# A change to a kernel

A Trainium2 kernel in raw Bass for eight cores. Each change is traced through the code before it is run; then its result is given, and at the end why.

## The inputs

The reference program's inputs, by name, type and shape, before any split over the cores:

~~~text
L0_attn_a_x: float32 [4, 512, 256]
L0_attn_a_qkv_w: float32 [16, 48]
L0_attn_a_conv_w0: float32 [8, 1, 3, 3]
L0_attn_a_conv_b0: float32 [8]
L0_attn_a_conv_w1: float32 [8, 1, 3, 3]
L0_attn_a_conv_b1: float32 [8]
L0_attn_a_proj_w: float32 [16, 16]
L0_attn_a_proj_b: float32 [16]
L0_attn_a_ln_w: float32 [16]
L0_attn_a_ln_b: float32 [16]
L0_attn_b_w_qkv: float32 [768, 256]
L0_attn_b_b_qkv: float32 [768]
L0_ffn_gate_W_packed: int32 [2048, 128]
L0_ffn_gate_scales: float32 [2048, 8]
L0_ffn_up_W_packed: int32 [2048, 128]
L0_ffn_up_scales: float32 [2048, 8]
L0_ffn_down_W_packed: int32 [256, 1024]
L0_ffn_down_scales: float32 [256, 64]
~~~

## The kernel

This version passes the check below. Parts that the changes do not touch are left out, as marked.

~~~python
from contextlib import ExitStack
import numpy as np
import concourse.bass as bass
from concourse import mybir
P = 128
CORES = 8
PAIR = 2
ROWS, D = 512, 256
RT = ROWS // P
OWN = ROWS // PAIR
QT = OWN // P
GRP = 32
OGRP = GRP // PAIR
KT = D // P
CH = 16
HCH = CH // 2
WIN = 8
HALVES = D // (WIN * CH)
WG = RT * HALVES
BLK = WIN * HCH
F = 2048
NCH = F // P
QB = 32
NH, HD = 16, 16
HG = P // HD
OW = 64
OUT = 2 * (HD + 1)
PR = 3
EPS = 1e-5
NEG = -1e30
X_EXP = 11
W_EXP = 12
I_EXP = -8
WB_EXP = 6
MAX_EXP = 8
MQK, MKQ = 2 * P, P // PAIR
C_ID = 0
C_MQK = C_ID + P
C_MKQ = C_MQK + MQK
C_COS = C_MKQ + MKQ
C_SIN = C_COS + ROWS
C_BOTH = C_SIN + ROWS
C_ALL = C_BOTH + OUT
QK_STRIP = {1: (0, 512), 0: (512, 256)}
KQ_STRIP = {0: (0, 256), 1: (256, 192), 3: (448, 64), 2: (512, 128)}
STRIPS = 640
PICKED = 4
MATRICES = ("gate", "up", "down")
QUARTERS = 4
PIECE = F // QUARTERS
PIECES = ((0, 0), (1, 0), (0, 1), (1, 1), (2, 0), (0, 2), (1, 2), (2, 1), (2, 2), (0, 3), (1, 3), (2, 3))
READY = {piece: n + 1 for n, piece in enumerate(PIECES)}
EARLY = 6
# ... lines 54 to 60 stand in the diff
a_qkv_ready a_qkv_out a_prod_dve a_prod_pool a_halved_dve a_halved_pool a_summed a_score_shifted a_exp_ready a_prob_ready a_xn_biased
a_branch_ready a_branch_t_ready a_branch_t_out a_second_t_out pb_wide_ready a_proj_ready
a_att_out a_sq_ready a_att_var a_weighted a_tok_ready a_stored0 a_stored1
gate_ready up_ready square_ready cubic_ready tanh_ready inter_ready inter_hi_ready inter_lo_ready
down_used down_finished f_done
b_weights_f32_in wb_hi_ready wb_lo_ready
b_qk_projected b_rope_sum b_rope_ready b_hi_ready b_lo_ready b_max_row_in
b_picked b_picked_out b_spilled0 b_spilled1 b_spilled2 b_spilled3 b_stacked0 b_stacked1 b_heads_set
b_v_ready b_v_out b_vhi_ready b_vlo_ready b_qk_ready b_max_taken b_max_scaled b_max_t_ready b_max_hi b_max_lo
b_max_in0 b_max_in1 b_kq_ready b_exp_ready b_phi_ready b_plo_ready b_plo_shared b_av_done
b_o_out b_o_t_ready
""".split()
LASTING = """
x_taken x_rows_in attn_b_weights_in a_back0 a_back1 codes_decoded weight_f32_ready weight_hi_ready weight_lo_ready x_out_stored
""".split() + [f"codes_in{n}" for n in range(len(PIECES))]
def program(nc, x, x_rows, a_qkv_blocks, a_shifted_blocks, a_proj_blocks, a_taps, a_conv_bias, a_proj_w, a_rows,
            b_qkv_t, b_bias_t, bv_row, ring_rows, head_picks, gate_words, gate_scale_t, up_words,
            up_scale_t, down_words, down_scale_t, consts, scratch, spill, out):
    f32, f16, bf16, i32 = mybir.dt.float32, mybir.dt.float16, mybir.dt.bfloat16, mybir.dt.int32
    ALU = mybir.AluOpType
    ACT = mybir.ActivationFunctionType
    AX = mybir.AxisListType
    ctx = ExitStack()
    with ctx:
        def sb(name, shape, dt=f32):
            return ctx.enter_context(nc.sbuf_tensor(name, shape, dt))
        s = {}
        for name in SIGNALS + LASTING:
            s[name] = ctx.enter_context(nc.semaphore(name))
        stage_signals = range(s[SIGNALS[0]].num, s[SIGNALS[-1]].num + 1)
        assert len(stage_signals) == len(SIGNALS)
        con = sb("con", [P, C_ALL])
        ident = con[:, C_ID:C_ID + P]
        cos_t = con[:, C_COS:C_COS + ROWS]
        sin_t = con[:, C_SIN:C_SIN + ROWS]
        both_parts = con[:, C_BOTH:C_BOTH + OUT]
        masks = sb("masks", [P, P + MQK + MKQ], bf16)
        eye_bf, mask_qk, mask_kq = masks[:, 0:P], masks[:, P:P + MQK], masks[:, P + MQK:P + MQK + MKQ]
        bd1 = sb("bd1", [P, 4, WIN, HCH])
        bd2 = sb("bd2", [P, 3 + 3, WIN, HCH])
        shifted = sb("shifted", [P, 3, WIN, HCH])
        bdp = sb("bdp", [P, WIN, CH])
        conv = sb("conv", [P, 2, 3, HCH])
        proj = sb("proj", [CH, CH])
        pb_wide = sb("pb_wide", [P, ROWS])
        conv_bias = sb("conv_bias", [CH, 1])
        conv_bias_wide = sb("conv_bias_wide", [CH, P])
        a_row = sb("a_row", [P, 3, CH])
        pb_, lw, lb = (a_row[:, n, :] for n in range(3))
        wb_hi = sb("wb_hi", [P, KT, 5, NH * HD], f16)
        wb_lo = sb("wb_lo", [P, KT, 5, NH * HD], f16)
        bqk = sb("bqk", [P, 2, 2, 2])
        picks = sb("picks", [P, PICKED, 2, 2, 4 * HD], f16)
        bv = sb("bv", [P, NH, HD])
        w_hi = [sb(f"w_hi{m}", [P, 2 * F], f16) for m in range(3)]
# ... lines 116 to 121 stand in the diff
        c_th = sb("c_th", [P, 1])
        c_dn = sb("c_dn", [P, 1])
        zeros = sb("zeros", [1, ROWS], f16)
        half_neg = sb("half_neg", [P, RT])
        row_memory = sb("row_memory", [P, 4 * RT * D])
        X, xn = (row_memory[:, n * RT * D:(n + 1) * RT * D].rearrange("p (j d) -> p j d", j=RT) for n in range(2))
        xh, xl = (row_memory[:, (6 + n) * ROWS:(7 + n) * ROWS].bitcast(f16).rearrange("p (k r) -> p k r", k=KT)
                  for n in range(2))
        stats = sb("stats", [P, RT, 6])
        mv = sb("mv", [P, RT, 2])
        veps = sb("veps", [P, RT])
        rstd = sb("rstd", [P, RT])
        PRODUCTS = 2 * WG * WIN * WIN * HCH
        CODES_AT = PRODUCTS
        QKV_AT = CODES_AT + 4 * F
        TEMPS_AT = QKV_AT + 2 * F
        arena = sb("arena", [P, TEMPS_AT + 3 * RT * D])
        arena_at = [0]
        def part(shape, dt=f32):
            n = int(np.prod(shape[1:]))
            size = n if dt in (f32, i32) else n // 2
            at = arena_at[0]
            arena_at[0] = at + size
            assert arena_at[0] <= TEMPS_AT + 3 * RT * D
            v = arena[0:shape[0], at:at + size]
            if dt != f32:
                v = v.bitcast(dt)
            names = "abcd"[:len(shape) - 1]
            if len(names) == 1:
                return v
            return v.rearrange(f"p ({' '.join(names)}) -> p {' '.join(names)}",
                               **{k: n for k, n in zip(names, shape[1:])})
        banks = ctx.enter_context(nc.psum_tensor("banks", [P, 8, 512], f32))
        def bank(i, n=1):
            return banks[:, i:i + n, :].rearrange("p a b -> p (a b)")
        def chain(eng, sem):
            count = [0]
            def link(ins):
                count[0] += 1
                ins.then_inc(sem, 1)
                eng.wait_ge(sem, count[0])
            return link
        def ln_gather(dve, link, tiles):
            for j in tiles:
                ins = nc.vector.bn_aggr(mv[:, j, :], stats[:, j, :])
            link(ins)
            here = slice(tiles[0], tiles[-1] + 1)
            nc.vector.tensor_scalar(veps[:, here], mv[:, here, 1], EPS, 2.0 ** (-2 * X_EXP), ALU.add, ALU.mult
                                    ).then_inc(s["var_ready"], 1)
        def ln_root(pool, tiles, n=0):
            pool.wait_ge(s["var_ready"], n + 1)
            here = slice(tiles[0], tiles[-1] + 1)
            nc.gpsimd.tensor_tensor(rstd[:, here], veps[:, here], half_neg[:, here], ALU.pow).then_inc(s["rstd_ready"], 1)
        def ln_apply(dve, src, tiles, n=0):
            dve.wait_ge(s["rstd_ready"], n + 1)
            for j in tiles:
                nc.vector.tensor_scalar(xn[:, j, :], src[:, j, :], mv[:, j, 0:1], rstd[:, j:j + 1],
                                        ALU.subtract, ALU.mult).then_inc(s["xn_ready"], 1)
        def keep_clock(o, count):
            for _ in range(count):
                nc.tensor.matmul(o, w_hi[0][:, F - P:F], w_hi[0][:, F - ROWS:F], start=True, stop=True)
        def turned_bank(n, kt):
            return bank((6, 4)[n] + kt)
        def transpose_rows(pe, columns, wait_products, parts):
            keep_clock(bank(0), wait_products)
            for n, tiles in enumerate(parts):
                for j in tiles:
                    pe.wait_ge(s["xn_ready"], j + 1)
                    for kt in range(KT):
                        ins = nc.tensor.transpose(turned_bank(n, kt)[:, j * P:(j + 1) * P], columns(xn[:, j, :], kt), ident)
                ins.then_inc(s["xt_ready"], 1)
                keep_clock(bank(0), 1)
        xna = sb("xna", [P, RT, D])
        a_back = xna
        a_stats = sb("a_stats", [P, RT, 6])
        a_mv = sb("a_mv", [P, RT, 2])
        a_veps = sb("a_veps", [P, RT])
# ... lines 199 to 252 left out
        def decode_codes(dve, link, n):
# ... lines 254 to 259 left out
            if n in VALUES_BY_POOL:
                nc.vector.tensor_scalar(sc, sc, rpow2[:, m:m + 1], None, ALU.mult)
# ... lines 262 to 264 left out
        def decode_values(eng, op, n):
# ... lines 266 to 272 left out
            for nib in range(2):
                if m < 2:
# ... lines 275 to 277 left out
                    for e in range(2):
                        if n in VALUES_BY_POOL:
                            ins = op.tensor_tensor(ov[:, e], v[:, e], g[:, e], ALU.mult)
                        else:
                            ins = op.scalar_tensor_tensor(ov[:, e], v[:, e], factor, g[:, e], ALU.mult, ALU.mult)
                else:
# ... lines 284 to 286 left out
                    if n in VALUES_BY_POOL:
                        ins = op.tensor_tensor(ov, v, g, ALU.mult)
                    else:
                        ins = op.scalar_tensor_tensor(ov, v, factor, g, ALU.mult, ALU.mult)
# ... lines 291 to 311 left out
        def products(eng, op, stage, mine, signal):
            br = stage % 2
            q, k, v = (window_view(qkv[br], br, w) for w in range(3))
            for g in mine:
# ... lines 316 to 327 left out
                op.tensor_tensor(prod[br][:, :, g].rearrange("p a (b c) -> p a b c", b=WIN), a, b, ALU.mult
# ... lines 329 to 336 left out
            p = prod[stage % 2][:, :, 2 * n:2 * n + 2]
            op.tensor_tensor(p[:, 0:HCH // 2], p[:, 0:HCH // 2], p[:, HCH // 2:], ALU.add).then_inc(s[signal], 1)
        def add_attention(dve, n):
            dve.wait_ge(s["x_rows_in"], 16)
            dve.wait_ge(s[f"a_back{n}"], 16 * QT)
            for j in range(n * QT, (n + 1) * QT):
                nc.vector.tensor_tensor(X[:, j], X[:, j], a_back[:, j], ALU.add).then_inc(s["x_taken"], 1)
        def prepare():
            with nc.Block() as block:
                @block.sync
                def _(sp):
                    def load_piece(n):
                        m, c2 = PIECES[n]
                        w, sc = ((gate_words, gate_scale_t), (up_words, up_scale_t), (down_words, down_scale_t))[m]
                        cols = slice(c2 * PIECE, (c2 + 1) * PIECE)
                        done = s[f"codes_in{n}"]
                        if m < 2:
                            sp.dma_start(words[m][:, cols], w[:, cols]).then_inc(done, 16)
                            sp.dma_start(scale[m][:, cols], sc[:, cols].unsqueeze(1).broadcast_to(
                                [D // QB, QB // 2, PIECE])).then_inc(done, 16)
                        else:
                            w_to, sc_to = codes_of(n)
                            for c in (2 * c2, 2 * c2 + 1):
                                sp.dma_start(sc_to[:, c % 2 * D:(c % 2 + 1) * D],
                                             sc[8 * c:8 * c + 8].unsqueeze(1).broadcast_to([8, QB // 2, D])
                                             ).then_inc(done, 16)
                            sp.dma_start(w_to.rearrange("p (c h) -> p c h", h=D),
                                         w.rearrange("(c p) h -> p c h", p=P)[:, 2 * c2:2 * c2 + 2]).then_inc(done, 16)
                    def attn_a(dst, src):
                        sp.dma_start(dst, src).then_inc(s["attn_a_weights_in"], 16)
                    for j in range(RT):
                        sp.dma_start(X[:, j], x[0, j * P:(j + 1) * P]).then_inc(s[f"a_x_in{j}"], 16)
                    sp.dma_start(con[:, 0:C_COS], consts[:, 0:C_COS]).then_inc(s["consts_in"], 16)
                    blocks = a_qkv_blocks.rearrange("p (b w t c) -> p b w t c", b=2, w=3, c=HCH)
                    attn_a(bd1[:, 0:3], blocks[:, 0])
                    attn_a(shifted[:].rearrange("p a b c -> p (a b c)"), a_shifted_blocks)
                    attn_a(conv[:].rearrange("p a b c -> p (a b c)"),
                           a_taps.unsqueeze(0).broadcast_to([P, 2 * 3 * HCH]))
                    attn_a(bd2[:, 0:3], blocks[:, 1])
                    attn_a(bdp[:].rearrange("p a b -> p (a b)"), a_proj_blocks)
                    attn_a(conv_bias[:], a_conv_bias)
                    attn_a(proj[:], a_proj_w)
                    attn_a(a_row[:].rearrange("p a b -> p (a b)"), a_rows.unsqueeze(0).broadcast_to([P, 3 * CH]))
                    for m, sc in enumerate((gate_scale_t, up_scale_t, down_scale_t)):
                        sp.dma_start(raw_scales[:, m, :], sc.rearrange("a (b n) -> (a b) n", n=P)
                                     ).then_inc(s["raw_scales_in"], 16)
                    for n, (m, c2) in enumerate(PIECES):
                        if m < 2 or c2 == 0:
                            load_piece(n)
                    sp.dma_start(con[:, C_COS:], consts[:, C_COS:]).then_inc(s["tables_in"], 16)
                    sp.dma_start(bqk[:].rearrange("p a b c -> p (a b c)"), b_bias_t
                                 ).then_inc(s["attn_b_weights_in"], 16)
                    sp.dma_start(picks[:].rearrange("p n w l m -> p (n w l m)"), head_picks
                                 ).then_inc(s["attn_b_weights_in"], 16)
                    sp.dma_start(bv[:].rearrange("p a b -> p (a b)"), bv_row.unsqueeze(0).broadcast_to([P, NH * HD])
                                 ).then_inc(s["attn_b_weights_in"], 16)
                    sp.wait_ge(s["a_xn_ready"], RT)
                    sp.dma_start(X, x_rows.rearrange("(j p) w -> p j w", p=P)).then_inc(s["x_rows_in"], 16)
                    sp.wait_ge(s["a_summed"], 4 * 4)
                    for n, (m, c2) in enumerate(PIECES):
                        if m == 2 and c2:
                            load_piece(n)
                    t4 = tok.rearrange("p (j c w) -> p j c w", j=RT, c=CH)
                    back = scratch.rearrange("c (q w) -> c q w", w=D)
                    for j in range(RT):
                        dst = scratch[:, j * P * CH:(j + 1) * P * CH].rearrange("c (p w) -> p c w", w=CH)
                        sp.wait_ge(s["a_tok_ready"], j + 1)
                        sp.dma_start(dst, t4[:, j]).then_inc(s[f"a_stored{j // QT}"], 16)
                    for o in range(PAIR):
                        sp.wait_ge(s[f"a_stored{o}"], 16 * QT)
                        for t in range(QT):
                            sp.dma_start(a_back[:, QT * o + t],
                                         back[t * CH // QT:(t + 1) * CH // QT, o * OGRP:(o + 1) * OGRP]
                                         ).then_inc(s[f"a_back{o}"], 16)
                    sp.wait_ge(s["x_rows_in"], 16)
                    sp.wait_ge(s["tables_in"], 16)
                    sp.wait_ge(s["attn_b_weights_in"], 16 * 3)
                @block.gpsimd
# ... lines 415 to 427 stand in the diff
                            if st == stage:
                                halve(pool, nc.gpsimd, stage, n, "a_halved_pool")
                    products_and_halves(0)
                    products_and_halves(1)
                    weight_lo(pool, 0)
                    pool.wait_ge(s["a_xt_ready"], 1)
                    xt3 = xna[:].rearrange("p j (t c) -> p (j t) c", c=CH)
                    nc.gpsimd.tensor_tensor(xt3, xt3, lb.unsqueeze(1).broadcast_to([P, RT * CH, CH]), ALU.add
                                            ).then_inc(s["a_xn_biased"], 1)
                    pool.wait_ge(s["a_prob_ready"], 1)
                    products_and_halves(2)
                    pool.wait_ge(s["a_prob_ready"], 2)
                    products_and_halves(3)
                    weight_lo(pool, 1)
                    decode_values(pool, nc.gpsimd, 2)
                    for m in range(2):
                        pool.wait_ge(s["a_att_out"], m + 1)
                        a3 = att[:, m * RT * D // 2:(m + 1) * RT * D // 2].rearrange("p (t c) -> p t c", c=CH)
                        nc.gpsimd.tensor_tensor(a3, a3, lw.unsqueeze(1).broadcast_to([P, RT * CH // 2, CH]), ALU.mult
                                                ).then_inc(s["a_weighted"], 1)
                    decode_values(pool, nc.gpsimd, EARLY - 3)
                    weight_lo(pool, 2)
                    weight_lo(pool, EARLY - 3)
                    weight_lo(pool, EARLY - 2)
                @block.scalar
                def _(act):
                    scale_a = float(HCH) ** -0.5
                    act.wait_ge(s["a_xt_ready"], 1)
                    for kt in range(KT):
                        nc.scalar.copy(xta[:, kt, :], bank(6 + kt)).then_inc(s["a_xt_out"], 1)
                    for kt in range(KT):
                        nc.scalar.copy(xtp[:, :, kt].rearrange("p a (i r) -> p a i r", r=4),
                                       bank(6 + kt).rearrange("p (i a r) -> p a i r", a=WIN, r=4)
                                       ).then_inc(s["a_xt_placed"], 1)
                    for n in range(WG):
                        br, m = divmod(n, 4)
                        act.wait_ge(s["a_qkv_ready"], n + 1)
                        nc.scalar.copy(qkv[br][:, 2 * m:2 * m + 2].rearrange("p a w b -> p (a w b)"), bank(n)
                                       ).then_inc(s["a_qkv_out"], 1)
                    weight_hi(act, 0)
                    for br in range(2):
                        act.wait_ge(s["a_score_shifted"], br + 1)
                        nc.scalar.activation(score[br][:], score[br][:], ACT.Exp, scale=scale_a
                                             ).then_inc(s["a_exp_ready"], 1)
                    for br in range(2):
                        act.wait_ge(s["a_summed"], 4 * (3 + br))
                        nc.scalar.copy(window_view(xbr[br], br), bank(2 + br).rearrange(
                            "p (g i c) -> p g i c", g=WG, c=HCH)).then_inc(s["a_branch_ready"], 1)
                        if br == 0:
                            weight_hi(act, 1)
                    act.wait_ge(s["a_branch_t_ready"], 1)
                    nc.scalar.copy(brt[0:BLK].rearrange("p a b -> p (a b)"), bank(4, 2)[0:BLK]
                                   ).then_inc(s["a_branch_t_out"], 1)
                    for m in range(2):
                        act.wait_ge(s["a_proj_ready"], m + 1)
                        h = slice(m * RT * D // 2, (m + 1) * RT * D // 2)
                        nc.scalar.activation(att2[:, h], bank(2 + m), ACT.Square).then_inc(s["a_sq_ready"], 1)
                        nc.scalar.copy(att[:, h], bank(2 + m)).then_inc(s["a_att_out"], 1)
                    weight_hi(act, 2)
                    weight_hi(act, EARLY - 3)
                    weight_hi(act, EARLY - 2)
                @block.tensor
                def _(pe):
                    pe.wait_ge(s["clock_words_set"], 1)
                    keep_clock(bank(0), 20)
                    pe.wait_ge(s["consts_in"], 16)
                    for j in range(RT):
                        pe.wait_ge(s["a_xn_ready"], j + 1)
                        for kt in range(KT):
                            ins = nc.tensor.transpose(bank(6 + kt)[:, j * P:(j + 1) * P],
                                                      xna[:, j, kt * P:(kt + 1) * P], ident)
                    ins.then_inc(s["a_xt_ready"], 1)
                    pe.wait_ge(s["conv_bias_ready"], 1)
# ... lines 501 to 506 stand in the diff
                    for j in range(RT):
                        for h in range(HALVES):
                            if j == 0:
                                pe.wait_ge(s["a_xt_out"], h + 1)
# ... lines 511 to 518 stand in the diff
                        for a in (2 * n, 2 * n + 1):
                            o = bank(4 + n)[:, (a % 2) * 4 * BLK:(a % 2 + 1) * 4 * BLK]
                            nc.tensor.matmul(o[:, 0:3 * BLK], rows[:, a, :], w2[:, 0:3 * BLK], start=True, stop=True)
                            taps = [t for t in range(3) if 0 <= a + t - 1 < WIN]
                            for t in taps:
                                ins = nc.tensor.matmul(o[:, 3 * BLK:4 * BLK], rows[:, a + t - 1, :],
                                                       w2[:, (3 + t) * BLK:(4 + t) * BLK],
                                                       start=t == taps[0], stop=t == taps[-1])
                        ins.then_inc(s["a_qkv_ready"], 1)
                    def sums(stage):
                        br = stage % 2
                        for n in range(4):
                            wait_products(pe, stage, n)
                            slices = HCH
                            for signal, mine in (("a_halved_dve", HALVED_BY_DVE), ("a_halved_pool", HALVED_BY_POOL)):
                                if (stage, n) in mine:
                                    pe.wait_ge(s[signal], mine.index((stage, n)) + 1)
                                    slices = HCH // 2
                            if n == 0 and stage < 2:
                                pe.wait_ge(s["a_qkv_out"], stage + 1)
                            o = bank(stage)[:, 2 * n * BLK:2 * (n + 1) * BLK]
                            for x_ in range(slices):
                                ins = nc.tensor.matmul(o, ident, prod[br][:, x_, 2 * n:2 * n + 2].rearrange(
                                    "p g b -> p (g b)"), start=x_ == 0, stop=stage < 2 and x_ == slices - 1)
                            if stage >= 2:
                                ins = nc.tensor.matmul(o.rearrange("p (g i c) -> p g i c", g=2, c=HCH), ident,
                                                       window_view(qkv[br], br, 3)[:, 2 * n:2 * n + 2],
                                                       start=False, stop=True)
                            ins.then_inc(s["a_summed"], 1)
                    for stage in range(4):
                        if stage >= 2:
                            keep_clock(bank(7), (12, 8)[stage - 2])
                        sums(stage)
                        if stage == 3:
                            pe.wait_ge(s["a_branch_ready"], 1)
                            for g in range(WG):
                                j, h = divmod(g, HALVES)
                                ins = nc.tensor.transpose(bank(4 + h)[0:BLK, j * P:(j + 1) * P],
                                                          xbr[0][:, g].rearrange("p a b -> p (a b)"), ident)
                            ins.then_inc(s["a_branch_t_ready"], 1)
                    pe.wait_ge(s["a_branch_ready"], 2)
                    for a in range(WIN):
                        ins = nc.tensor.matmul(bank(6, 2)[BLK:, a * P:(a + 1) * P],
                                               xbr[1][:, a].rearrange("p a b -> p (a b)"), ident,
                                               start=True, stop=True)
                    ins.then_inc(s["a_branch_t_ready"], 1)
                    pe.wait_ge(s["pb_wide_ready"], 1)
                    for m in range(2):
                        nc.tensor.matmul(bank(2 + m), ident, pb_wide[:], start=True, stop=False,
                                         skip_group_check=True)
                    pe.wait_ge(s["a_branch_t_out"], 1)
                    pe.wait_ge(s["a_second_t_out"], 1)
                    for j in range(RT):
                        for h in range(HALVES):
                            o = bank(2, 2)[:, (j * HALVES + h) * P:(j * HALVES + h + 1) * P]
                            ins = nc.tensor.matmul(o, brt[:, h, j * P:(j + 1) * P],
                                                   bdp[:].rearrange("p a b -> p (a b)"), start=False,
                                                   stop=j % 2 == 1 and h == HALVES - 1, skip_group_check=True)
                        if j % 2:
                            ins.then_inc(s["a_proj_ready"], 1)
                @block.vector
                def _(dve):
                    link = chain(dve, s["dve_chain"])
                    nc.vector.memset(w_hi[0][:, F - ROWS:F], 0.0).then_inc(s["clock_words_set"], 1)
                    for j in range(RT):
                        dve.wait_ge(s[f"a_x_in{j}"], 16)
                        ins = nc.vector.bn_stats(a_stats[:, j, :], X[:, j, :])
                    link(ins)
                    for j in range(RT):
                        ins = nc.vector.bn_aggr(a_mv[:, j, :], a_stats[:, j, :])
                    link(ins)
                    nc.vector.tensor_scalar(a_veps[:], a_mv[:, :, 1], EPS, None, ALU.add
                                            ).then_inc(s["a_var_ready"], 1)
                    dve.wait_ge(s["a_rstd_ready"], 1)
                    for j in range(RT):
                        nc.vector.tensor_scalar(xna[:, j, :], X[:, j, :], a_mv[:, j, 0:1],
                                                a_rstd[:, j:j + 1], ALU.subtract, ALU.mult
                                                ).then_inc(s["a_xn_ready"], 1)
                    dve.wait_ge(s["attn_a_weights_in"], 16 * 8)
                    for tap in range(3):
                        taps = [conv[:, br, tap, :].unsqueeze(1).broadcast_to([P, WIN, HCH]) for br in range(2)]
                        nc.vector.tensor_tensor(bd2[:, 3 + tap], bd2[:, 2], taps[1], ALU.mult)
                        ins = nc.vector.tensor_tensor(shifted[:, tap], shifted[:, tap], taps[0], ALU.mult)
                    link(ins)
                    nc.vector.tensor_copy(conv_bias_wide[:], conv_bias[:].broadcast_to([CH, P])
                                          ).then_inc(s["conv_bias_ready"], 1)
                    link(nc.vector.tensor_tensor(bd1[:, 3], shifted[:, 0], shifted[:, 1], ALU.add))
                    nc.vector.tensor_tensor(bd1[:, 3], bd1[:, 3], shifted[:, 2], ALU.add
                                            ).then_inc(s["blocks_ready"], 1)
# ... lines 608 to 613 stand in the diff
                    for rows, w, mean in ((bdp[:], WIN, centre[:]),
                                          (pb_.unsqueeze(1), 1, centre[:, 0:1])):
                        n = rows.shape[0]
                        link(nc.vector.tensor_reduce(mean, rows, AX.X, ALU.add))
                        link(nc.vector.tensor_scalar(mean, mean, -1.0 / CH, None, ALU.mult))
                        link(nc.vector.tensor_tensor(rows, rows, mean.unsqueeze(2).broadcast_to([n, w, CH]), ALU.add))
                    nc.vector.tensor_copy(pb_wide[:].rearrange("p (t c) -> p t c", c=CH),
# ... lines 621 to 627 stand in the diff
                    link(nc.vector.tensor_scalar(rpow2[:], rpow2[:], 2.0 ** (W_EXP + 14), None, ALU.mult))
                    decode(dve, link, 0)
                    def softmax(br):
                        s64 = score[br][:].rearrange("p g i j -> p (g i) j")
                        S = bank(br).rearrange("p (w j) -> p w j", j=WIN)
                        dve.wait_ge(s["a_summed"], 4 * (br + 1))
                        link(nc.vector.tensor_reduce(smx[:], S, AX.X, ALU.max))
                        nc.vector.tensor_tensor(s64, S, smx[:].unsqueeze(2).broadcast_to([P, WG * WIN, WIN]),
                                                ALU.subtract).then_inc(s["a_score_shifted"], 1)
                    def probabilities(br):
                        s64 = score[br][:].rearrange("p g i j -> p (g i) j")
                        r = rsum[br][:].rearrange("p g i -> p (g i)")
                        dve.wait_ge(s["a_exp_ready"], br + 1)
                        link(nc.vector.tensor_reduce(r, s64, AX.X, ALU.add))
                        link(nc.vector.reciprocal(r, r))
                        nc.vector.tensor_tensor(s64, s64, r.unsqueeze(2).broadcast_to([P, WG * WIN, WIN]), ALU.mult
                                                ).then_inc(s["a_prob_ready"], 1)
                        dve.wait_ge(s["a_prob_ready"], br + 1)
                    def halves(stage):
                        for st, n in HALVED_BY_DVE:
                            if st == stage:
                                halve(dve, nc.vector, stage, n, "a_halved_dve")
                    def products_and_halves(stage):
                        products(dve, nc.vector, stage, BY_DVE, "a_prod_dve")
                        halves(stage)
                    products_and_halves(0)
                    products(dve, nc.vector, 1, BY_DVE, "a_prod_dve")
                    softmax(0)
                    halves(1)
                    probabilities(0)
                    products_and_halves(2)
                    softmax(1)
                    decode_codes(dve, link, 1)
                    probabilities(1)
                    products_and_halves(3)
                    decode_values(dve, nc.vector, 1)
                    decode_codes(dve, link, 2)
                    link(nc.vector.tensor_copy(masks[:], con[:, C_ID:C_ID + P + MQK + MKQ]))
                    back = 2.0 ** -(X_EXP + W_EXP)
                    link(nc.vector.tensor_scalar(c_th[:], pow2[:, 0:1], 0.7978845608028654 * back, None, ALU.mult))
                    link(nc.vector.tensor_scalar(c_sq[:], pow2[:, 0:1], 0.044715 ** 0.5 * back, None, ALU.mult))
                    link(nc.vector.tensor_tensor(c_dn[:], pow2[:, 0:1], pow2[:, 1:2], ALU.mult))
                    link(nc.vector.tensor_scalar(c_dn[:], c_dn[:], pow2[:, 2:3], 2.0 ** -(W_EXP + I_EXP),
                                                 ALU.mult, ALU.mult))
                    dve.wait_ge(s["attn_b_weights_in"], 16 * 3)
                    link(nc.vector.tensor_scalar(bqk[:], bqk[:], 2.0 ** (X_EXP + WB_EXP), None, ALU.mult))
                    TH = RT * CH // 2
                    full = [P, TH, CH]
                    def half_of(t, m):
                        return t[:, m * RT * D // 2:(m + 1) * RT * D // 2].rearrange("p (t c) -> p t c", c=CH)
                    dve.wait_ge(s["a_branch_t_ready"], 2)
                    o = brt[BLK:].rearrange("p f (i a r) -> p f a i r", a=WIN, r=4)
                    for m in range(2):
                        for f in range(HALVES):
                            ins = nc.vector.tensor_copy(o[:, f, 4 * m:4 * m + 4], bank(6 + m)[BLK:].rearrange(
                                "p (a f i r) -> p f a i r", f=2, i=16, r=4)[:, f])
                    ins.then_inc(s["a_second_t_out"], 1)
                    decode_codes(dve, link, EARLY - 3)
                    for m in range(2):
                        h = slice(m * TH, (m + 1) * TH)
                        dve.wait_ge(s["a_sq_ready"], m + 1)
                        nc.vector.tensor_reduce(v16[:, h], half_of(att2, m), AX.X, ALU.add).then_inc(s["a_att_var"], 1)
                    dve.wait_ge(s["a_att_var"], 2)
                    link(nc.vector.tensor_scalar(v16[:], v16[:], 1.0 / CH, EPS, ALU.mult, ALU.add))
                    link(nc.vector.tensor_scalar(r16[:].bitcast(i32), v16[:].bitcast(i32), -0.5, float(0x5F3759DF),
                                                 ALU.mult, ALU.add))
                    for _ in range(3):
                        link(nc.vector.scalar_tensor_tensor(t16[:], r16[:], -0.5, r16[:], ALU.mult, ALU.mult))
                        link(nc.vector.tensor_tensor(t16[:], t16[:], v16[:], ALU.mult))
                        link(nc.vector.scalar_tensor_tensor(r16[:], t16[:], 1.5, r16[:], ALU.add, ALU.mult))
                    dve.wait_ge(s["a_xn_biased"], 1)
                    for m in range(2):
                        h = slice(m * TH, (m + 1) * TH)
                        dve.wait_ge(s["a_weighted"], m + 1)
                        link(nc.vector.tensor_tensor(half_of(att, m), half_of(att, m),
                                                     r16[:, h].unsqueeze(2).broadcast_to(full), ALU.mult))
                        for j in range(m * RT // 2, (m + 1) * RT // 2):
# ... lines 705 to 717 left out
        def feed_forward(last):
# ... lines 719 to 726 left out
            with nc.Block() as block:
# ... lines 728 to 854 left out
                def _(dve):
                    link = chain(dve, s["dve_chain"])
                    for n, these in enumerate(parts):
                        if not last:
                            if n:
                                add_attention(dve, n)
                            for j in these:
                                dve.wait_ge(s["x_taken"], j + 1)
                                ins = nc.vector.bn_stats(stats[:, j, :], X[:, j, :])
                            link(ins)
                        ln_gather(dve, link, these)
                    for n, these in enumerate(parts):
                        ln_apply(dve, X, these, n)
# ... lines 868 to 875 left out
                    def cubic(i):
# ... lines 877 to 879 left out
                        nc.vector.scalar_tensor_tensor(cub[i % 2], sq[i % 2], 1.0, gate_bank(i), ALU.add, ALU.mult
                                                       ).then_inc(s["cubic_ready"], 1)
                    for i in range(NST):
# ... lines 883 to 887 left out
                        if not last and 0 <= i - 1 - WB_AT < WB_PIECES:
                            n = i - 1 - WB_AT
                            dve.wait_ge(s["wb_hi_ready"], n + 1)
                            nc.vector.scalar_tensor_tensor(wb_piece(wb_parts[1], n), wb_piece(wb32, n), 2.0 ** WB_EXP,
                                                           wb_piece(wb_parts[0], n), ALU.mult, ALU.subtract
                                                           ).then_inc(s["wb_lo_ready"], 1)
                        dve.wait_ge(s["tanh_ready"], i + 1)
                        link(nc.vector.scalar_tensor_tensor(gl[i % 2], th[i % 2], 1.0, gate_bank(i),
                                                            ALU.add, ALU.mult))
# ... lines 897 to 899 left out
                        nc.vector.scalar_tensor_tensor(inter[i % R], gl[i % 2],
                                                       0.5 * 2.0 ** (I_EXP - 2 * (X_EXP + W_EXP)),
                                                       up_bank(i), ALU.mult, ALU.mult
# ... lines 903 to 909 left out
                    for j in range(tiles):
                        dve.wait_ge(s["down_finished"], j // per_bank + 1)
                        nc.vector.scalar_tensor_tensor((xn if last else X)[:, j], down_tile(j), c_dn[:, 0:1], X[:, j],
                                                       ALU.mult, ALU.add).then_inc(s["f_done"], 1)
                        if not last and j:
                            dve.wait_ge(s["f_done"], j)
                            nc.vector.bn_stats(stats[:, j - 1, :], X[:, j - 1, :])
                    if not last:
                        dve.wait_ge(s["f_done"], RT)
                        link(nc.vector.bn_stats(stats[:, RT - 1, :], X[:, RT - 1, :]))
# ... lines 920 to 965 left out
        def attention_b():
            with nc.Block() as block:
# ... lines 968 to 1094 left out
                def _(pe):
# ... lines 1096 to 1148 left out
                    def max_turn(q):
# ... lines 1150 to 1152 left out
                        nc.tensor.transpose(max_bank(q)[0:2 * QT, 0:P],
                                            nmax[:, 2 * QT * q:2 * QT * (q + 1)], ident
# ... lines 1155 to 1228 left out
                def _(dve):
                    link = chain(dve, s["dve_chain"])
                    ln_gather(dve, link, range(RT))
                    ln_apply(dve, X, range(RT))
# ... lines 1233 to 1237 left out
                    def rope(t):
                        g, which = turn_of(t)
                        w = wide(which)
                        for swap, (dst, table) in enumerate(((qf, cos_t), (rsin, sin_t))):
# ... lines 1242 to 1246 left out
                            nc.vector.scalar_tensor_tensor(o, src, bqk[:, which, swap, g:g + 1], tab,
                                                           ALU.add, ALU.mult).then_inc(s["b_rope_sum"], 1)
# ... lines 1249 to 1251 left out
                    def values_out():
                        dve.wait_ge(s["b_v_ready"], 1)
                        for j in range(RT):
                            ins = nc.vector.scalar_tensor_tensor(
                                vf[:, j],
                                bank(6 + j // 2)[:, (j % 2) * D:(j % 2 + 1) * D].rearrange(
                                    "p (n c) -> p n c", c=HD), 2.0 ** -(X_EXP + WB_EXP), bv[:], ALU.mult, ALU.add)
# ... lines 1259 to 1262 left out
                    def maxima(n):
                        for k, (t, (o, w)) in enumerate(QK_STRIP.items()):
                            dve.wait_ge(s["b_qk_ready"], QT * n + k + 1)
                            nc.vector.tensor_reduce(nmax[:, QT * n + t:QT * n + t + 1],
                                                    bank(score_base(n), ring)[:, o:o + w], AX.X, ALU.max,
                                                    negate=True).then_inc(s["b_max_taken"], 1)
                        if n % 2:
                            m = nmax[:, QT * (n - 1):QT * (n + 1)]
                            dve.wait_ge(s["b_max_taken"], QT * (n + 1))
                            nc.vector.tensor_scalar(m, m, 2.0 ** -MAX_EXP, None, ALU.mult
# ... lines 1273 to 1279 left out
                    def rows_out(h):
# ... lines 1281 to 1283 left out
                        link(nc.vector.tensor_tensor(osc[:], T[:, :, :, 0:HD],
                                                     rec[:].unsqueeze(3).broadcast_to([P, QT, NH // 2, HD]), ALU.mult))
                        xo = X[:, 0:QT, h * P:(h + 1) * P].rearrange("p j (n c) -> p j n c", c=HD)
# ... lines 1287 to 1308 left out
                    for j in range(QT):
                        ins = nc.vector.bn_stats(stats[:, j, :], X[:, j, :])
# ... lines 1311 to 1375 left out
    both = np.stack([bias[:, :, 0:2], np.roll(bias[:, :, 0:2], HD // 2, -1)])
# ... lines 1377 to 1385 left out
    for core in range(CORES):
# ... lines 1387 to 1406 left out
~~~

## The check

Each version is built for the chip and then run in the instruction-level simulator with its race detector on. The run must end, and the outputs must be finite and agree with the reference within bounds. A version can fail by a data race, a semaphore race, a deadlock, NaN or inf, wrong values, a read of memory that it has not written, or a refusal by the build. The simulator fills memory that was never written with NaN and refuses most reads of bytes that still belong to an earlier tile.

## Change 1, to the kernel above

~~~diff
--- before.py
+++ after.py
@@ -54,7 +54,7 @@
 SIGNALS = """
 consts_in tables_in attn_a_weights_in
 constants_set clock_words_set blocks_ready conv_bias_ready conv_bias_projected conv_bias_taken
-raw_scales_in scale_max_ready scale_max_all
+raw_scales_in scale_max_ready scale_max_turned scale_max_spread scale_max_all scale_max_taken
 var_ready rstd_ready xn_ready xt_ready xt_evacuated xt_lo_ready
 dve_chain pool_chain
 a_x_in0 a_x_in1 a_x_in2 a_x_in3 a_var_ready a_rstd_ready a_xn_ready a_xt_ready a_xt_out a_xt_placed
@@ -116,6 +116,9 @@
         w_lo = [sb(f"w_lo{m}", [P, 2 * F], f16) for m in range(3)]
         smax = sb("smax", [P, 3])
         gmax = sb("gmax", [P, 3])
+        smax_own = sb("smax_own", [3, 1])
+        smax_diag = sb("smax_diag", [3, 3])
+        ones = sb("ones", [3, P])
         pow2 = sb("pow2", [P, 3])
         rpow2 = sb("rpow2", [P, 3])
         c_sq = sb("c_sq", [P, 1])
@@ -415,13 +418,11 @@
                 def _(pool):
                     nc.gpsimd.memset(half_neg[:], -0.5).then_inc(s["constants_set"], 1)
                     nc.gpsimd.memset(zeros[:], 0.0).then_inc(s["constants_set"], 1)
-                    pool.wait_ge(s["constants_set"], 2)
+                    nc.gpsimd.memset(ones[:], 1.0).then_inc(s["constants_set"], 1)
+                    pool.wait_ge(s["constants_set"], 3)
                     pool.wait_ge(s["a_var_ready"], 1)
                     nc.gpsimd.tensor_tensor(a_rstd[:], a_veps[:], half_neg[:, 0:RT], ALU.pow
                                             ).then_inc(s["a_rstd_ready"], 1)
-                    pool.wait_ge(s["scale_max_ready"], 1)
-                    nc.gpsimd.partition_all_reduce(gmax[:], smax[:], P, bass.bass_isa.ReduceOp.max
-                                                   ).then_inc(s["scale_max_all"], 1)
                     def products_and_halves(stage):
                         products(pool, nc.gpsimd, stage, BY_POOL, "a_prod_pool")
                         for st, n in HALVED_BY_POOL:
@@ -501,6 +502,8 @@
                     pe.wait_ge(s["attn_a_weights_in"], 16 * 8)
                     nc.tensor.matmul(bank(5)[:, 0:CH], conv_bias_wide[:], proj[:], start=True, stop=True
                                      ).then_inc(s["conv_bias_projected"], 1)
+                    pe.wait_ge(s["scale_max_ready"], 1)
+                    nc.tensor.transpose(bank(5)[0:3, P:2 * P], smax[:], ident).then_inc(s["scale_max_turned"], 1)
                     keep_clock(bank(0), 2)
                     pe.wait_ge(s["blocks_ready"], 1)
                     w1 = bd1[:].rearrange("p w t c -> p (w t c)")
@@ -511,8 +514,14 @@
                             ins = nc.tensor.matmul(bank(j)[:, h * 4 * BLK:(h + 1) * 4 * BLK],
                                                    xta[:, h, j * P:(j + 1) * P], w1, start=True, stop=True)
                         ins.then_inc(s["a_qkv_ready"], 1)
+                        if j == 1:
+                            pe.wait_ge(s["constants_set"], 3)
+                            pe.wait_ge(s["scale_max_spread"], 1)
+                            nc.tensor.matmul(bank(5)[:, 2 * P:2 * P + 3], ones[:], smax_diag[:], start=True, stop=True
+                                             ).then_inc(s["scale_max_all"], 1)
                     pe.wait_ge(s["a_xt_placed"], KT)
                     pe.wait_ge(s["conv_bias_taken"], 1)
+                    pe.wait_ge(s["scale_max_taken"], 1)
                     w2 = bd2[:].rearrange("p w t c -> p (w t c)")
                     rows = xtp.rearrange("p a h r -> p a (h r)")
                     for n in range(4):
@@ -608,6 +617,10 @@
                     dve.wait_ge(s["raw_scales_in"], 16 * 3)
                     nc.vector.tensor_reduce(smax[:], raw_scales[:], AX.X, ALU.max, apply_absolute_value=True
                                             ).then_inc(s["scale_max_ready"], 1)
+                    dve.wait_ge(s["scale_max_turned"], 1)
+                    link(nc.vector.tensor_reduce(smax_own[:], bank(5)[0:3, P:2 * P], AX.X, ALU.max))
+                    nc.vector.tensor_scalar(smax_diag[:], ident[0:3, 0:3], smax_own[:, 0:1], None, ALU.mult
+                                            ).then_inc(s["scale_max_spread"], 1)
                     dve.wait_ge(s["conv_bias_projected"], 1)
                     nc.vector.tensor_tensor(pb_, pb_, bank(5)[:, 0:CH], ALU.add).then_inc(s["conv_bias_taken"], 1)
                     dve.wait_ge(s["conv_bias_taken"], 1)
@@ -621,7 +634,9 @@
                                           pb_.unsqueeze(1).broadcast_to([P, ROWS // CH, CH])
                                           ).then_inc(s["pb_wide_ready"], 1)
                     dve.wait_ge(s["scale_max_all"], 1)
-                    link(nc.vector.tensor_scalar(gmax[:], gmax[:], 1e-30, None, ALU.max))
+                    nc.vector.tensor_scalar(gmax[:], bank(5)[:, 2 * P:2 * P + 3], 1e-30, None, ALU.max
+                                            ).then_inc(s["scale_max_taken"], 1)
+                    dve.wait_ge(s["scale_max_taken"], 1)
                     link(nc.vector.tensor_scalar(pow2[:].bitcast(i32), gmax[:].bitcast(i32), 0x7F800000, None,
                                                  ALU.bitwise_and))
                     link(nc.vector.reciprocal(rpow2[:], pow2[:]))
~~~

### Trace

1. The hunks in order.
   - Hunk 1 adds `scale_max_turned`, `scale_max_spread` and `scale_max_taken` inside `SIGNALS`.
   - Hunk 2 adds `smax_own` [3,1], `smax_diag` [3,3] and `ones` [3,128], all fp32 in SBUF.
   - Hunk 3 adds a third GpSimd memset, raises the wait to 3, and removes the wait on `scale_max_ready` together with `partition_all_reduce`.
   - Hunk 4 adds a TensorE transpose of `smax` into bank 5, partitions 0-2, columns 128-255.
   - Hunk 5 adds, at `j == 1`, a matmul into bank 5, 128 partitions, columns 256-258, and a later wait on `scale_max_taken`.
   - Hunk 6 adds two VectorE instructions: a reduce out of bank 5 and a write of `smax_diag`.
   - Hunk 7 makes the `gmax` clamp read bank 5, columns 256-258.

2. Names and count. `stage_signals` spans `SIGNALS[0]` to `SIGNALS[-1]`, and the three names stand in the middle of that list, so the assertion on the range length still agrees. The printed names number well under 256. Growth in SBUF is about 528 bytes per partition. The printed large tensors (arena 94208, row_memory 16384, the six weight tensors 49152, wb 10240, and the rest) come to about 190 KB against roughly 208 KiB; left-out tensors prevent a full total, and the growth is small.

3. GpSimd. Three memsets each give `constants_set` one increment, and `pool.wait_ge(s["constants_set"], 3)` needs all three. TensorE's wait for 3 therefore orders `ones` before its use. The removed `pool.wait_ge(s["scale_max_ready"], 1)` guarded only the removed reduction's read of `smax`; the printed GpSimd code does not read `smax` there.

4. Does the transpose read written data? `pe.wait_ge(s["scale_max_ready"], 1)` follows the `tensor_reduce` that writes all of `smax[:]`. TensorE has already waited for `consts_in`, so `ident` is present. Input [128,3] gives output [3,128], which fits `bank(5)[0:3, P:2 * P]`. The output is fp32 in PSUM. The earlier `bank(5)[:, 0:CH]` result keeps its data: a new start clears bits and not bytes.

5. Deadlock? Before VectorE reaches `dve.wait_ge(s["scale_max_turned"], 1)` it has issued `conv_bias_ready`, `blocks_ready` and `scale_max_ready`, which are everything TensorE needs from it to reach the transpose. TensorE then passes `blocks_ready`, does j = 0 and j = 1 once ScalarE has raised `a_xt_out` to 2, and waits for `scale_max_spread`. VectorE reaches that increment needing only `scale_max_turned`. VectorE's later `scale_max_all` comes from TensorE at j = 1, before TensorE waits for `conv_bias_taken` or `scale_max_taken`. The chain goes forward with no cycle.

6. VectorE operands. `smax_own` is produced through `link`, which waits on completion, so the pointer scalar in `tensor_scalar(smax_diag[:], ident[0:3, 0:3], smax_own[:, 0:1], ...)` is fresh. VectorE did not itself wait for `consts_in`, but it waited for `scale_max_turned`, which TensorE raised after that wait, so `ident` is ordered transitively. Each instruction has at most one PSUM input. All SBUF inputs start at partition 0.

7. Values. `ones` is [3,128] and `smax_diag` is [3,3] with the three maxima on its diagonal. `ones.T @ smax_diag` gives [128,3], each row holding the maxima, with zeros as the other addends. That is what the reduction gave, and the shape matches `gmax`. The clamp to 1e-30 follows, then `dve.wait_ge(s["scale_max_taken"], 1)` before the bit mask. No wrong value is visible.

8. Bank 5 in order, TensorE against VectorE. TensorE writes columns 0-15 (`conv_bias_projected`), then columns 128-255 (`scale_max_turned`). VectorE's first read, `bank(5)[0:3, P:2 * P]`, waits for `scale_max_turned`; matmuls complete in program order, so both writes are done. TensorE's intervening work is `keep_clock(bank(0), 2)` and the j loop into banks 0 and 1, so bank 5 is quiet for that read.

9. Next, the matmul at j = 1. It is gated by:
   ~~~
   pe.wait_ge(s["constants_set"], 3)
   pe.wait_ge(s["scale_max_spread"], 1)
   ~~~
   `scale_max_spread` is raised by the write of `smax_diag`. The instruction that follows that write on VectorE is
   ~~~
   dve.wait_ge(s["conv_bias_projected"], 1)
   nc.vector.tensor_tensor(pb_, pb_, bank(5)[:, 0:CH], ALU.add).then_inc(s["conv_bias_taken"], 1)
   ~~~
   Its wait was met long before, so it can start at once. Is this read ordered with the matmul into `bank(5)[:, 2 * P:2 * P + 3]`? The read's completion is `conv_bias_taken`, and TensorE waits for that only after the whole j loop, at `pe.wait_ge(s["conv_bias_taken"], 1)`. In the other direction, VectorE waits for `scale_max_all` only after this read. Neither direction has an edge.

10. Do disjoint columns close it? Columns 0-15 and 256-258 are different bytes, but both lie in the 2 KiB bank 5, and both instructions cover partitions 0-127, all four quadrants. The Trainium skill's PSUM page states that a TensorE write and a VectorE read on one bank and quadrant collide even at disjoint columns, that the hardware does not arbitrate, and that PSUM must be guarded by bank and quadrant rather than by address. The columns do not save it.

11. Can the two meet in time? If TensorE reaches j = 1 early and stands at `scale_max_spread`, one increment releases it while VectorE issues the `pb_` read as its next instruction. TensorE after the transpose has two 512-column matmuls and four fp32 w1 matmuls first, against two short VectorE instructions, so on many schedules the read may finish first. That margin is only timing, and no semaphore expresses it.

12. Remaining places. The `gmax` read waits for `scale_max_all`, which follows the matmul. The later `bank(4 + n)` writes, n = 1 being bank 5, wait for `conv_bias_taken` and `scale_max_taken`, so both last VectorE reads of the bank precede them. ScalarE's copy of bank 5 waits for `a_qkv_ready` at 6. These are closed.

13. Weighing. Operands, values and progress hold. The one open pair is the ones matmul writing bank 5 against the `pb_` addition reading bank 5, unordered in both directions. The forecast is a data race of the PSUM bank kind. The doubt is whether the detector judges by order or by actual overlap, since the likely timing keeps the two apart.

Verdict before the run: it fails with a data race (chance of passing: 24 in 100).

### Result

The version failed with a data race.

~~~text
PsumBankConflict: PSUM bank conflict (core 0): PE WRITE(banks) and the earlier DVE READ(banks) both use PSUM bank 5, partitions 0-31, and nothing orders them: the earlier instruction is DVE instruction #27 and engine PE is only synchronized with DVE instructions through #26.
Prior Instruction I-558 : DVE TensorTensor wait:S[conv_bias_projected]>=1 out=[dt.float32@a_row_set:[[48, 128], [1, 16]]] in=[dt.float32@a_row_set:[[48, 128], [1, 16]], dt.float32@banks_set+2560:[[4096, 128], [1, 16]]] op=AluOpType.add  update:S[conv_bias_taken]++1
Current Instruction I-297 :  PE Matmult wait:S[scale_max_spread]>=1 out=[dt.float32@banks_set+2816:[[4096, 128], [1, 3]]] in=[dt.float32@smax_diag_set:[[3, 3], [1, 3]], dt.float32@ones_set:[[128, 3], [1, 128]]] start_tensor_calc=True stop_tensor_calc=True tile_size=(32, 128) tile_position=(0, 0)  update:S[scale_max_all]++1
~~~

## Trying a fix

Steps 9 to 11 found this: Current Instruction I-297 is the `ones` matmul behind `scale_max_spread`, prior I-558, DVE instruction #27, is the `pb_` addition, and PE is synchronized only through #26, the `smax_diag` write. The repair must wait for `conv_bias_taken` before that matmul.

~~~diff
--- before.py
+++ after.py
@@ -518,4 +518,5 @@
                             pe.wait_ge(s["constants_set"], 3)
                             pe.wait_ge(s["scale_max_spread"], 1)
+                            pe.wait_ge(s["conv_bias_taken"], 1)
                             nc.tensor.matmul(bank(5)[:, 2 * P:2 * P + 3], ones[:], smax_diag[:], start=True, stop=True
                                              ).then_inc(s["scale_max_all"], 1)
~~~

`conv_bias_taken` is raised once, by the completed `pb_` addition, so the matmul into bank 5 now follows that read. No cycle arises: VectorE reaches the addition needing `scale_max_turned` and `conv_bias_projected`, both raised before the j loop, and waits for `scale_max_all` only afterwards. The later bank 5 writes keep their waits, and no memory or semaphore is added. The remaining risk is a second fault hidden in left-out lines, which looks small. Chance of passing: 92 in 100.

The patched version passed the check.

The pass confirms that the wait on `conv_bias_taken` orders the pair without a deadlock; the patched version was not run on a chip. It cures the fault, giving up only the freedom of the addition and the matmul to overlap. "The repair must wait for `conv_bias_taken`" is too strict: placing the `pb_` addition before the `smax_diag` write would let `scale_max_spread` cover it. That order was not run.

## Why change 1 failed

The deciding rule is on the Trainium skill's PSUM page: accesses by two engines must be kept apart by bank and quadrant, not by address.

Before the change, no TensorE write to bank 5 stood between the convolution-bias matmul and the wait on `conv_bias_taken`, so that wait protected the `pb_` read.

A run of the failing version on a chip could go wrong: by that page an overlap raises `PSUM_COLLISION`, and a colliding read mostly gets wrong data.

The trace in hindsight. Steps 9 and 10 decided it, and they hold. Step 5's list is inexact: to reach the transpose TensorE also needs `clock_words_set` and `a_xn_ready` from VectorE, and it awaits `blocks_ready` only after the transpose. VectorE raises all of them before it waits for `scale_max_turned`, so the finding of no deadlock stands.

Recounted: 528 bytes of growth, 94208 for the arena, four w1 matmuls before the ones matmul, and `a_qkv_ready` at 6 for ScalarE's copy of bank 5 all hold. Step 2 could not form a full total because tensors are left out; the build's success settles space.

Step 13 doubted whether the detector judges by order or by overlap. The message settles that with "nothing orders them". Step 11's timing margin was a guess and remains not run.

To carry over. When a change places a new matmul result in a PSUM bank, check that every VectorE or ScalarE access, read or write, to the same bank and quadrants is ordered before or after the new write, disjoint columns included. A semaphore raised by the instruction just before such an access does not cover the access.
